# A change to a kernel

A Trainium2 kernel in raw Bass. Each change is traced through the code before it is run; then its result is given, and at the end why.

## The inputs

From the reference program:

~~~python
kernel_name = 'mk_flamingo_gated_d2_seqx_r4_1784e0'
~~~

The reference program's inputs, by name, type and shape:

~~~text
x: float32 [4, 512, 512]
itok_BxS_13_99985: int32 [4, 512]
ctx_2048: float32 [4, 512, 512]
g_xattn: float32 [2]
g_ffn: float32 [2]
L0_ffn_w_gate: float32 [2048, 512]
L0_ffn_w_up: float32 [2048, 512]
L0_ffn_w_down: float32 [512, 2048]
L1_xattn_gamma: float32 []
L1_ffn_gate_w: float32 [512, 64]
L1_ffn_bias: float32 [64]
L1_ffn_w_gate: float32 [64, 512, 192]
L1_ffn_w_up: float32 [64, 512, 192]
L1_ffn_w_down: float32 [64, 192, 512]
L1_ffn_ws_gate: float32 [512, 192]
L1_ffn_ws_up: float32 [512, 192]
L1_ffn_ws_down: float32 [192, 512]
~~~

## The kernel

This version passes the check below. Parts that the changes do not touch are left out, as marked.

~~~python
from contextlib import ExitStack, contextmanager
import numpy as np
import concourse.bass as bass
from concourse import mybir
F32 = mybir.dt.float32
BF16 = mybir.dt.bfloat16
FP8 = mybir.dt.float8e4
F32R = mybir.dt.float32r
I32 = mybir.dt.int32
I16 = mybir.dt.int16
ALU = mybir.AluOpType
ACT = mybir.ActivationFunctionType
AX = mybir.AxisListType
P = 128
D = 512
B, S = 4, 512
T = B * S
NT = T // P
KD = D // P
EPS = 1e-5
VOCAB = 25000
E0 = 4
SLOTS = NT + E0 - 1
# ... lines 24 to 26 left out
BLK = 32
# ... lines 28 to 43 left out
ROWS = T + CAP
RW = D + E1
def need(eng, sem, value):
    if isinstance(value, int) and value <= 0:
        return
    eng.wait_ge(sem, value)
# ... lines 50 to 52 left out
    def __init__(self, eng, sem, done=0):
        self.eng, self.sem, self.fixed = eng, sem, done
        self.turn, self.per = None, 0
    def link(self, ins, plain=False):
        ins.then_inc(self.sem, 1)
        self.fixed += 1
        self.eng.wait_ge(self.sem, self.fixed if self.turn is None else self.turn * self.per + self.fixed)
        if plain:
            stand(self.eng)
        return ins
# ... lines 63 to 71 left out
def build(nc, x, ids, ctx, g_xattn, g_ffn, w_gate, w_up, w_down, gamma, gate_w, bias,
# ... lines 73 to 77 left out
    gain = nc.dram_tensor("gain", [T + SLOTS * P, D], F32, kind="Internal").ap()
    rows = nc.dram_tensor("rows", [ROWS, RW], F32, kind="Internal").ap()
    odd_sum = nc.dram_tensor("odd_sum", [ROWS, D], F32, kind="Internal").ap()
    with ExitStack() as st:
        def sb(name, shape, dt=F32):
            return st.enter_context(nc.sbuf_tensor(name, shape, dt))
        def sem(name):
            return st.enter_context(nc.semaphore(name))
# ... lines 86 to 91 left out
        X = sb("X", [P, NT, D])
        CT = sb("CT", [P, B, KD, S])
        SLAB = sb("SLAB", [P, 48 * 256])
# ... lines 95 to 99 left out
        neg_half = sb("neg_half", [P, 1])
# ... lines 101 to 122 left out
        x_in = sem("x_in")
        ids_in, g_in = sem("ids_in"), sem("g_in")
# ... lines 125 to 136 left out
        y_stored = [sem(f"y_stored{r}") for r in range(2)]
# ... lines 138 to 194 left out
        gain_v = gain[0:T, :].rearrange("(i p) d -> p i d", p=P)
        PARTS = ((0, 1), (1, 4), (4, 8), (8, NT))
        def blocks(a, n=BLK):
            return a.rearrange("p (b n) -> p b n", n=n)
        def spread(a, n=BLK):
            return a.unsqueeze(2).to_broadcast([a.shape[0], a.shape[1], n])
# ... lines 201 to 204 left out
        def live(i, shift, low=0, high=NT):
            return not isinstance(i, int) or low <= i + shift < high
        yg_in = [sem(f"yg_in{r}") for r in range(4)]
        x1_ready, rstd1_ready, hinv_ready, hy_ready, hc_ready, qh_ready = (
            sem(n) for n in ("x1_ready", "rstd1_ready", "hinv_ready", "hy_ready", "hc_ready", "qh_ready"))
        hn_ready = sem("hn_ready")
# ... lines 211 to 216 left out
        NBH, NBI = D // BLK, HI // BLK
        hn = arena(2 * D).rearrange("p (r d) -> p r d", r=2)
        hy = arena(D)
        hmax = arena(NBH)
        hm = arena(2 * NBH).rearrange("p (r n) -> p r n", r=2)
        hinv = arena(NBH)
        hc = arena(D // 4, FP8)
        qh = arena(D, BF16).rearrange("p (r d) -> p r d", r=2)
# ... lines 225 to 243 left out
        AHEAD = 4
        R1 = 8
        st1 = arena(R1 * 6).rearrange("p (r n) -> p r n", r=R1)
        mv1 = arena(R1 * 2).rearrange("p (r n) -> p r n", r=R1)
        rs1 = arena(R1 * 2).rearrange("p (r n) -> p r n", r=R1)
# ... lines 249 to 257 left out
        stats3_ready, rstd3_ready, zero2_set, spare_stored, sw_in, bias_in = (
            sem(n) for n in ("stats3_ready", "rstd3_ready", "zero2_set", "spare_stored", "sw_in", "bias_in"))
# ... lines 260 to 265 left out
        pv_done, x_added, x3_ready = (sem(n) for n in ("pv_done", "x_added", "x3_ready"))
# ... lines 267 to 281 left out
        zero2 = arena(RW)
# ... lines 283 to 294 left out
        PW = 7
# ... lines 296 to 314 left out
        def load_pair(sp, t, read=None, used_up=None):
            gate_up, down = spots[t % PW]
            for n in range(2):
                need(sp, read, 2 * (t - PW) + n + 1)
                for g, view in enumerate((ew_gate_v, ew_up_v)):
                    dst = gate_up[:, KD * F1 * (2 * n + g):KD * F1 * (2 * n + g + 1)]
                    sp.dma_start(dst, view[:, 2 * t + n, :]).then_inc(ew_in[t % PW][0], 16)
            need(sp, used_up, t - PW + 1)
            sp.dma_start(down, ew_down_v[:, t, :]).then_inc(ew_in[t % PW][0], 16)
        def row_deviations(pool, own, g):
            four = slice(4 * g, 4 * g + 4)
            pool.wait_ge(stats3_ready, g + 1)
            own.link(pool.tensor_scalar(rstd[:, four], mv[:, four, 1], EPS, None, ALU.add))
            pool.tensor_tensor(rstd[:, four], rstd[:, four], neg_half[:, 0:1].to_broadcast([P, 4]), ALU.pow).then_inc(rstd3_ready, 1)
        xn_ready, xn_turned, xnt_out = (sem(n) for n in ("xn_ready", "xn_turned", "xnt_out"))
        xn_stored, XN0 = k_in, 16 * NT // 4
        lg_done, lg_out, lg_turned, score_ready = sem("lg_done"), sem("lg_out"), sem("lg_turned"), sem("score_ready")
# ... lines 332 to 340 stand in the diff
        GEC = GROUPS + TOPG
        used[0] = 0
        scores_sb = arena(NE).rearrange("p (i e) -> p i e", e=E1)
# ... lines 344 to 353 left out
        sh = arena(KD * D).rearrange("p (n d) -> p n d", n=KD)
        hs = [ct_flat[:, 2 * T + NE:2 * T + NE + SW], ct_flat[:, 3 * T + NE:3 * T + NE + SW]]
# ... lines 356 to 362 left out
        keys = xnb.rearrange("p r d -> p (r d)")[:, 0:T // 2]
        sc_b = ct_flat[:, 0:NE].rearrange("p (i e) -> p i e", e=E1)
        tmp = ct_flat[:, NE:2 * NE].rearrange("p (i e) -> p i e", e=E1)
        lgb = ct_flat[:, 2 * T - 2 * D:2 * T].rearrange("p (r d) -> p r d", r=2)
        both = ct_flat[0:CAP, T:T + 2 * E1].rearrange("p (h e) -> p h e", h=2)
        list_c = ct_flat[0:CAP, T + 2 * E1:T + 3 * E1]
        selw = ct_flat[:, 2 * T:2 * T + NE].rearrange("p (i e) -> p i e", e=E1)
        keyt_flat = ct_flat[:, 3 * T:3 * T + NE]
        keyt = keyt_flat.rearrange("p (n h e) -> p h n e", h=2, e=E1)
        half_lists = ct_flat[:, NE:NE + CAP]
        emp = ct_flat[0:CAP, T + 3 * E1:T + 5 * E1].rearrange("p (n e) -> p n e", n=2)
# ... lines 374 to 379 stand in the diff
            return 2 * g + m + 1
        TURN = (0, 1, 4, 5)
        def rest_of(a):
# ... lines 383 to 385 left out
        GR, OR, PAIRS = 8, 6, E1 // 2
        g_in6 = [sem(f"gathered{r}") for r in range(GR)]
        added = [sem("even_added"), sem("odd_added")]
# ... lines 389 to 401 stand in the diff
        sg = arena(2 * F1).rearrange("p (r f) -> p r f", r=2)
        h6 = arena(4 * F1).rearrange("p (r n f) -> p r n f", r=2, n=2)
        assert used[0] <= SHARED
# ... lines 405 to 408 left out
        def gate_up_of(e):
            return spots[e // 2 % PW][0][:, 2 * KD * F1 * (e % 2):2 * KD * F1 * (e % 2 + 1)].rearrange("p (n k f) -> p n k f", n=2, k=KD)
        def down_of(t):
            return spots[t % PW][1].rearrange("p (m d) -> p m d", m=3)
        with nc.Block() as block:
            @block.sync
            def _(sp):
# ... lines 416 to 420 left out
                sp.dma_start(idi[0:NT, :], ids_v).then_inc(ids_in, 16)
                for b in range(B):
                    sp.dma_start(X[:, 4 * b:4 * b + 4, :], ctx_v[:, 4 * b:4 * b + 4, :]).then_inc(c_in[b], 16)
                load_w(0)
                sp.dma_start(gates[:, 0:2], g_xattn.rearrange("(a n) -> a n", a=1).to_broadcast([P, 2])).then_inc(g_in, 16)
                sp.dma_start(gates[:, 2:4], g_ffn.rearrange("(a n) -> a n", a=1).to_broadcast([P, 2])).then_inc(g_in, 16)
                sp.dma_start(gam[:, :], gamma.rearrange("(a n) -> a n", a=1).to_broadcast([P, 1])).then_inc(g_in, 16)
                sp.wait_ge(h_in[0], 16)
                load_w(1)
                for j in range(SLOTS):
                    if j in TILED and tile_at(j) + 2 < NT:
                        load_w(tile_at(j) + 2)
                    if 1 <= j <= NT // 2:
                        need(sp, c_turned, NT)
                        sp.dma_start(X[:, 2 * j - 2:2 * j, :], x_v[:, 2 * j - 2:2 * j, :]).then_inc(x_in, 16)
                def turn_i(i, h):
                    sp.wait_ge(iq_ready, 2 * i + h + 1)
                    need(sp, down_done, i)
                    sp.wait_ge(halves_in[h], HALVES0 + 16 * i)
                    sp.dma_start_transpose(IT[:, HI * h:HI * (h + 1)].rearrange("p (k s) -> p k s", s=P),
                                           qi[:, i % 2, h, :]).then_inc(halves_in[h], 16)
                def turn_q(i):
                    sp.wait_ge(qh_ready, i + 1)
                    need(sp, gu_done, 4 * i - 4)
                    sp.wait_ge(queries_in, QUERIES0 + 16 * (i - 1))
                    sp.dma_start_transpose(QT[:, i % 2, :].rearrange("p (k s) -> p k s", s=P), qh[:, i % 2, :]).then_inc(queries_in, 16)
                for i in range(NT):
                    if i:
                        turn_i(i - 1, 0)
# ... lines 450 to 455 stand in the diff
                sp.wait_ge(gu_done, 4 * NT)
                sp.wait_ge(down_done, NT)
                for t in range(2):
                    load_pair(sp, t)
# ... lines 460 to 463 left out
                sp.dma_start(biasb, bias.rearrange("(a n) -> a n", a=1).to_broadcast([P, E1])).then_inc(bias_in, 16)
# ... lines 465 to 467 left out
                for h in range(2):
                    sp.dma_start(wsd[h * FR:(h + 1) * FR, 1, :], sw_down[P:F1, :]).then_inc(sw_in, 16)
                sp.wait_ge(zero2_set, 1)
# ... lines 471 to 508 stand in the diff
                own.link(pool.memset(ident[:, :], 0.0))
                own.link(pool.affine_select(out=ident[:, :], in_=ident[:, :], compare_op=ALU.not_equal, fill=1.0,
# ... lines 511 to 516 left out
                pool.memset(neg_half[:, :], -0.5).then_inc(made, 1)
# ... lines 518 to 525 left out
                def gather(j):
                    need(pool, h_turned, j - HR + 1)
                    pool.indirect_dma_start(hin[:, j % HR, :], None, x_rows,
                                            bass.IndirectOffsetOnAxis(ap=token[:, j:j + 1], axis=0)).then_inc(h_in[j % HR], 16)
                def deviation(j):
                    r = j % 4
                    pool.wait_ge(h_stats, j + 1)
                    own.link(pool.tensor_scalar(hrs[:, r, 0:1], hmv[:, r, 1:2], EPS, None, ALU.add))
                    own.link(pool.tensor_tensor(hrs[:, r, 0:1], hrs[:, r, 0:1], neg_half[:, 0:1], ALU.pow))
                    pool.tensor_scalar(hrs[:, r, 1:2], hmv[:, r, 0:1], hrs[:, r, 0:1], -1.0, ALU.mult, ALU.mult).then_inc(h_rstd, 1)
                def normal(n):
                    pool.wait_ge(winv_ready, n + 1)
                    need(pool, wu_ready, n - 1)
                    pool.tensor_tensor(blocks(wy[:, n % 2, :]), blocks(wraw[:, n % 2, :]), spread(winv[:, n % 4, :]),
                                       ALU.mult).then_inc(wy_ready, 1)
# ... lines 541 to 547 left out
                def scatter(j):
# ... lines 549 to 551 left out
                    pool.indirect_dma_start(gain, bass.IndirectOffsetOnAxis(ap=target[:, j:j + 1], axis=0),
                                            ysb[:, j % 2, :], None).then_inc(y_stored[j % 2], 16)
                for j in range(SLOTS):
# ... lines 555 to 562 left out
                    if j + HR < SLOTS:
                        gather(j + HR)
                for n in REST[1:]:
                    normal(n)
                scatter(SLOTS - 1)
# ... lines 568 to 574 stand in the diff
                    if i < AHEAD:
                        pool.wait_ge(x1_ready, i + n)
                    else:
                        pool.wait_ge(entered, ENTERED0 + i + n - AHEAD)
                    need(pool, hn_ready, i + n - R1)
                    own.link(pool.tensor_scalar(rs1[:, r:r + n, 0], mv1[:, r:r + n, 1], EPS, None, ALU.add))
                    own.link(pool.tensor_tensor(rs1[:, r:r + n, 0], rs1[:, r:r + n, 0], neg_half[:, 0:1].to_broadcast([P, n]), ALU.pow))
                def offset_x(i, n):
                    r = i % R1
                    own.link(pool.tensor_tensor(rs1[:, r:r + n, 1], mv1[:, r:r + n, 0], rs1[:, r:r + n, 0], ALU.mult))
                    pool.tensor_scalar(rs1[:, r:r + n, 1], rs1[:, r:r + n, 1], -1.0, None, ALU.mult).then_inc(rstd1_ready, 1)
                def normal_h(i):
                    pool.wait_ge(hinv_ready, i + 1)
                    need(pool, hc_ready, i)
                    pool.tensor_tensor(blocks(hy), blocks(hn[:, i % 2, :]), spread(hinv), ALU.mult).then_inc(hy_ready, 1)
                def back_h(i, par):
                    pool.wait_ge(hc_ready, i + 1)
                    if i == 2:
                        pool.wait_ge(qh_turned, 1)
                    elif i > 2:
                        pool.wait_ge(queries_in, QUERIES0 + 16 * (i - 2))
                    pool.tensor_tensor(blocks(qh[:, par, :]), blocks(hc), spread(hm[:, par, :]), ALU.mult).then_inc(qh_ready, 1)
                def normal_i(i, h, par):
                    pool.wait_ge(iinv_ready, i * 2 + (h + 1))
                    need(pool, ic_ready, i * 2 + (h - 1))
                    pool.tensor_tensor(blocks(iy[:, h, :]), blocks(inter[:, par, h, :]), spread(iinv[:, h, :]),
                                       ALU.mult).then_inc(iy_ready, 1)
                def back_i(i, h, par):
                    pool.wait_ge(ic_ready, i * 2 + (h + 1))
                    if i >= 2:
# ... lines 605 to 615 stand in the diff
                def step(i, par):
                    if live(i, -1):
                        back_i(i - 1, 1, 1 - par)
                    if live(i, 1):
                        back_h(i + 1, 1 - par)
                    if i % 2 and i + AHEAD < NT:
                        deviation_x(i + AHEAD - 1, 2)
                        offset_x(i + AHEAD - 1, 2)
                    if live(i, 0):
                        normal_i(i, 0, par)
                    if live(i, 2):
                        normal_h(i + 2)
# ... lines 628 to 633 left out
                def query_deviations(g):
# ... lines 635 to 638 left out
                    own.link(pool.tensor_scalar(rstd[:, tiles], mv[:, tiles, 1], EPS, None, ALU.add))
                    own.link(pool.tensor_tensor(rstd[:, tiles], rstd[:, tiles],
                                                neg_half[:, 0:1].to_broadcast([P, 4]), ALU.pow))
                    pool.tensor_scalar(rstd[:, tiles], rstd[:, tiles], SCALE, None, ALU.mult).then_inc(rstd2_ready, 1)
# ... lines 643 to 646 left out
                for s in range(STEPS4):
# ... lines 648 to 650 left out
                    for h in range(2):
                        last = pool.tensor_tensor(prob[s % 4][:, h, :], prob[s % 4][:, h, :],
                                                  rec[:, s % 4, h:h + 1].to_broadcast([P, D]), ALU.mult)
                    last.then_inc(p_ready, 1)
                    if s == 0:
                        pool.memset(zero2, 0.0).then_inc(zero2_set, 1)
# ... lines 657 to 659 left out
                own.link(pool.iota(keyi, pattern=[[-P, NT]], base=T, channel_multiplier=-1))
                own.link(pool.iota(rowi, pattern=[[0, 1]], base=T, channel_multiplier=1))
# ... lines 662 to 666 left out
                def shared_product(g):
                    for m in range(2):
                        pool.wait_ge(ssil_ready, up_count(g, m))
                        pool.wait_ge(ub_ready, up_count(g, m))
# ... lines 671 to 684 stand in the diff
                    pool.indirect_dma_start(xg[0:CAP, e % GR, :], None, rows,
                                            bass.IndirectOffsetOnAxis(ap=idx[0:CAP, e:e + 1], axis=0)).then_inc(g_in6[e % GR], 16)
                def add(e):
                    need(pool, added[e % 2], e // 2 * 16)
                    pool.wait_ge(o_ready, e + 1)
                    pool.indirect_dma_start((out, odd_sum)[e % 2], bass.IndirectOffsetOnAxis(ap=idx[0:CAP, e:e + 1], axis=0),
                                            ob[0:CAP, e % OR, :], None, compute_op=ALU.add).then_inc(added[e % 2], 16)
                pool.wait_ge(idx_ready, 1)
# ... lines 693 to 710 stand in the diff
                    add(e)
                    if e + GR + 2 < E1:
                        gather(e + GR + 2)
# ... lines 714 to 724 stand in the diff
                own.link(dve.memset(scan[:, :, 0:PAD, :], 0.0))
                dve.wait_ge(ids_in, 16)
                dve.tensor_copy(idf[0:NT, :], idi[0:NT, :]).then_inc(idf_ready, 1)
                dve.wait_ge(id_turned, 1)
                own.link(dve.tensor_copy(tid, bank(0)[:, 0:NT]))
                for n, low in enumerate(BOUNDS):
                    own.link(dve.tensor_scalar(ge[:, n, :], tid, float(low), None, ALU.is_ge))
                own.link(dve.tensor_scalar(hot[:, :, 0], tid, float(BOUNDS[0]), None, ALU.is_lt))
                own.link(dve.tensor_tensor(hot[:, :, 1], ge[:, 0, :], ge[:, 1, :], ALU.subtract))
                own.link(dve.tensor_tensor(hot[:, :, 2], ge[:, 1, :], ge[:, 2, :], ALU.subtract))
                dve.tensor_copy(hot[:, :, 3], ge[:, 2, :]).then_inc(hot_ready, 1)
                dve.wait_ge(iota_set, 3)
                own.link(dve.tensor_scalar(cnt[:, 12:12 + SLOTS + 1], iota_f[:, 0:SLOTS + 1], float(P), None, ALU.mult))
# ... lines 738 to 741 left out
                while stride < NT:
                    own.link(dve.tensor_tensor(scan[:, 1 - a, PAD:], scan[:, a, PAD:], scan[:, a, PAD - stride:PAD + NT - stride], ALU.add))
# ... lines 744 to 746 left out
                own.link(dve.tensor_tensor(cmp, total.unsqueeze(2).to_broadcast([P, E0, NT]),
                                           cnt[:, 12:12 + NT].unsqueeze(1).to_broadcast([P, E0, NT]), ALU.is_gt))
# ... lines 749 to 767 left out
                dve.tensor_tensor(picks[:, :, 1, :], at_tile, iota_f[:, 0:NT].unsqueeze(2).to_broadcast([P, NT, SLOTS]),
                                  ALU.mult).then_inc(picks_ready, 1)
# ... lines 770 to 777 left out
                dve.scalar_tensor_tensor(out=token, in0=cnt[:, 64:64 + SLOTS], scalar=float(P), in1=bank(3)[:, 0:SLOTS],
                                         op0=ALU.mult, op1=ALU.add).then_inc(token_ready, 1)
# ... lines 780 to 784 left out
                dve.tensor_tensor(target, pads[:, 0, :], token, ALU.add).then_inc(target_ready, 1)
# ... lines 786 to 790 left out
                def scales(n):
# ... lines 792 to 795 left out
                    dve.tensor_scalar(winv[:, n % 4, :].bitcast(I16), wm[:, n % 4, :, 0].bitcast(I16), -1.0, float(254 << 7),
                                      ALU.mult, ALU.add).then_inc(winv_ready, 1)
                def push(n):
                    dve.wait_ge(ws_ready, n + 1)
                    dve.scalar_tensor_tensor(out=wu, in0=ws[:, n % 2, :], scalar=W_BASE, in1=wy[:, n % 2, :],
                                             op0=ALU.add, op1=ALU.add).then_inc(wu_ready, 1)
                def pull(n):
                    dve.wait_ge(wu_ready, n + 1)
                    dve.scalar_tensor_tensor(out=wc[:, n % 2, :], in0=ws[:, n % 2, :], scalar=W_BASE, in1=wu,
                                             op0=ALU.add, op1=ALU.subtract).then_inc(wc_ready, 1)
# ... lines 806 to 809 left out
                    dve.tensor_tensor(twos(wq[:, n % 2, :]), twos(wc[:, n % 2, :]),
                                      wm[:, n % 4].unsqueeze(2).to_broadcast([P, NB3, BLK // 2, 2]), ALU.mult).then_inc(wq_ready, 1)
                def twos(a):
                    return a.rearrange("p (b n two) -> p b n two", n=BLK // 2, two=2)
                def measure(j):
# ... lines 815 to 817 left out
                    dve.bn_aggr(hmv[:, j % 4, :], hst[:, j % 4, :]).then_inc(h_stats, 1)
                def product(j):
                    dve.wait_ge(sil_ready, j + 1)
                    need(dve, a_turned, j - 1)
                    dve.tensor_tensor(prod[:, j % 2, :], sil[:, j % 2, :], bank(2 + j % 2), ALU.mult).then_inc(a_ready, 1)
# ... lines 823 to 851 left out
                def enter(i):
                    dve.wait_ge(yg_in[next(n for n, (low, high) in enumerate(PARTS) if low <= i < high)], 16)
                    own.link(dve.bn_stats(st1[:, i % R1, :], X[:, i, :]))
                    dve.bn_aggr(mv1[:, i % R1, :], st1[:, i % R1, :]).then_inc(x1_ready, 1)
                def measure_h(i, par):
                    dve.wait_ge(hn_ready, i + 1)
                    need(dve, hy_ready, i)
                    need(dve, qh_ready, i - 1)
                    own.link(dve.tensor_reduce(hmax, blocks(hn[:, par, :]), AX.X, ALU.max, apply_absolute_value=True))
                    own.link(dve.tensor_tensor(hm[:, par, :].bitcast(I32), hmax.bitcast(I32), mask_c[:, 0:NBH], ALU.bitwise_and))
                    dve.tensor_tensor(hinv.bitcast(I32), inv_c[:, 0:NBH], hm[:, par, :].bitcast(I32), ALU.subtract).then_inc(hinv_ready, 1)
                def cast_h(i):
                    dve.wait_ge(hy_ready, i + 1)
                    need(dve, qh_ready, i)
                    dve.scalar_tensor_tensor(out=hc, in0=hy, scalar=A_TOP, in1=floor_c.to_broadcast([P, D]),
                                             op0=ALU.min, op1=ALU.max, saturate=False).then_inc(hc_ready, 1)
                def product_i(i, c, par):
# ... lines 869 to 871 left out
                    dve.tensor_tensor(inter[:, par, c // 2, (c % 2) * D:(c % 2 + 1) * D], gsil[:, c % 2, :], bank(2 + c % 2),
                                      ALU.mult).then_inc(inter_ready, 1)
                def measure_i(i, h, par):
# ... lines 875 to 877 left out
                    own.link(dve.tensor_reduce(imax, blocks(inter[:, par, h, :]), AX.X, ALU.max, apply_absolute_value=True))
                    own.link(dve.tensor_tensor(im[:, par, h, :].bitcast(I32), imax.bitcast(I32), mask_c, ALU.bitwise_and))
                    dve.tensor_tensor(iinv[:, h, :].bitcast(I32), inv_c, im[:, par, h, :].bitcast(I32), ALU.subtract).then_inc(iinv_ready, 1)
                def cast_i(i, h):
                    dve.wait_ge(iy_ready, i * 2 + (h + 1))
                    need(dve, iq_ready, i * 2 + (h - 1))
                    dve.scalar_tensor_tensor(out=ic[:, h, :], in0=iy[:, h, :], scalar=A_TOP, in1=floor_c.to_broadcast([P, HI]),
                                             op0=ALU.min, op1=ALU.max, saturate=False).then_inc(ic_ready, 1)
                def leave(i):
                    dve.wait_ge(down_done, i + 1)
                    dve.scalar_tensor_tensor(out=X[:, i, :], in0=bank(7), scalar=tgate[:, 5:6], in1=X[:, i, :],
                                             op0=ALU.mult, op1=ALU.add).then_inc(down_read, 1)
                def measure_x(i):
                    dve.wait_ge(down_read, i + 1)
                    own.link(dve.bn_stats(stats[:, i, :], X[:, i, :]))
                    last = dve.bn_aggr(mv[:, i, :], stats[:, i, :])
                    last.then_inc(x2_ready, 1)
                dve.wait_ge(y_out, SLOTS)
# ... lines 896 to 906 stand in the diff
                    dve.tensor_scalar(qn[:, i % 2, :], X[:, i, :], mv[:, i, 0:1], rstd[:, i:i + 1],
                                      ALU.subtract, ALU.mult).then_inc(q_ready, 1)
                def largest(s):
                    dve.wait_ge(s_done, s + 1)
                    need(dve, e_ready, s - 3)
                    dve.tensor_reduce(nmax[:, s % 4, :], bank(2 * (s % 2), 2).rearrange("p (h d) -> p h d", h=2), AX.X, ALU.max,
# ... lines 913 to 924 left out
                def leave_v(i):
                    dve.wait_ge(pv_done, i + 1)
                    dve.scalar_tensor_tensor(out=X[:, i, :], in0=bank(VBANK), scalar=tgate[:, 4:5], in1=X[:, i, :],
                                             op0=ALU.mult, op1=ALU.add).then_inc(x_added, 1)
                def measured(i):
                    dve.wait_ge(x_added, i + 1)
                    dve.bn_stats(stats[:, i, :], X[:, i, :]).then_inc(x3_ready, 1)
# ... lines 932 to 971 left out
                def row(i):
# ... lines 973 to 977 left out
                    dve.tensor_scalar(xnb[:, i % 8, :], X[:, i, :], mv[:, i, 0:1], rstd[:, i:i + 1],
                                      ALU.subtract, ALU.mult).then_inc(xn_ready, 1)
# ... lines 980 to 983 left out
                for g in range(1, GROUPS4):
                    if g == GROUPS4 - 2:
                        dve.wait_ge(p_turned, 2 * STEPS4)
                        dve.wait_ge(spare_stored, 64)
# ... lines 988 to 1025 left out
                def route(h):
# ... lines 1027 to 1030 left out
                    high, low = most[:, 0:half // 2], most[:, half // 2:half]
# ... lines 1032 to 1063 left out
                    dve.scalar_tensor_tensor(out=keyt[:, h], in0=ext[:, tiles, 0:E1], scalar=-1.5 * BIG, in1=spread(keyc[:, tiles], E1),
                                             op0=ALU.is_le, op1=ALU.mult).then_inc(key_ready, 1)
                def weights(h):
# ... lines 1067 to 1072 left out
                    dve.tensor_tensor(selw[:, tiles], selw[:, tiles], spread(rsum[:, tiles], E1), ALU.mult).then_inc(rw_ready, 1)
# ... lines 1074 to 1089 left out
                own.link(dve.scalar_tensor_tensor(out=list_c, in0=both[:, 0, :], scalar=0.0, in1=bank(7)[0:CAP, 2 * E1:3 * E1],
                                                  op0=ALU.is_equal, op1=ALU.mult))
                own.link(dve.tensor_tensor(list_c, list_c, both[:, 0, :], ALU.add))
                dve.tensor_scalar(emp[:, 0, :], list_c, 0.0, None, ALU.is_equal)
                own.link(dve.tensor_scalar(emp[:, 1, :], list_c, -1.0, float(T), ALU.mult, ALU.add))
                own.link(dve.scalar_tensor_tensor(out=emp[:, 0, :], in0=emp[:, 0, :], scalar=rowf[0:CAP, 0:1],
                                                  in1=emp[:, 1, :], op0=ALU.mult, op1=ALU.add))
                dve.tensor_copy(idx[0:CAP, :], emp[:, 0, :]).then_inc(idx_ready, 1)
                def hidden(e):
# ... lines 1099 to 1102 left out
                    dve.scalar_tensor_tensor(out=h6[0:CAP, t % 2, e % 2, :], in0=bank(2 + e % 2)[0:CAP, F1:2 * F1],
                                             scalar=xg[0:CAP, e % GR, D + e:D + e + 1], in1=sg[0:CAP, e % 2, :],
                                             op0=ALU.mult, op1=ALU.mult).then_inc(h6_ready, 1)
                def hidden_columns(t):
                    dve.wait_ge(h6_turned, t + 1)
                    need(dve, y6_done, t - 1)
                    dve.tensor_copy(hT6[:, t % 2].rearrange("p m c -> p (m c)"), bank(6 + t % 2)[:, 0:3 * CAP]).then_inc(ht6_out, 1)
                def result(e):
                    dve.wait_ge(y6_done, e // 2 + 1)
                    need(dve, added[e % 2], ((e - OR) // 2 + 1) * 16)
# ... lines 1113 to 1119 stand in the diff
                        hidden(2 * t + 2)
                    hidden_columns(t)
                    if t + 1 < PAIRS:
                        hidden(2 * t + 3)
                    result(2 * t)
                    result(2 * t + 1)
                dve.wait_ge(ssil_ready, up_count(GCH - 1, 0))
                dve.tensor_tensor(hs_l[:, 0:D], ssil_l[:, 0:D], bank(1), ALU.mult).then_inc(hs_ready, 1)
# ... lines 1128 to 1134 stand in the diff
                                             op0=ALU.mult, op1=ALU.add).then_inc(sh_ready, 1)
            @block.tensor
            def _(pe):
                def turn_ctx(t):
                    pe.wait_ge(c_in[t // 4], 16)
                    need(pe, ct_out, t - 1)
                    for k in range(KD):
                        last = pe.transpose(bank(4 + t % 2)[:, k * P:(k + 1) * P], X[:, t, k * P:(k + 1) * P], ident[:, :])
# ... lines 1143 to 1219 left out
                def turn_q(i, par):
                    pe.wait_ge(qh_ready, i + 1)
# ... lines 1222 to 1358 left out
                def shared_up(g, m):
                    if g > 0:
                        pe.wait_ge(ssil_ready, up_count(g - 1, m))
                        pe.wait_ge(ub_ready, up_count(g - 1, m))
                    for n in ((0, 2), (1,))[m]:
                        last = hidden_product(pe, (bank(0), bank(6), bank(1)), wsgu, n, lambda k: XG[:, g, k, :])
                    last.then_inc(sgu_done, 1)
                def shared_down(g, two, into, product):
                    pe.wait_ge(hs_ready, 2 * g + 2)
                    for n in range(2):
                        pe.matmul(bank(into[n]), product[:, (2 * two + n) * P:(2 * two + n + 1) * P], wsd[:, 0, :], start=True, stop=False)
                    for n in range(2):
                        rows_n = slice(n * FR, (n + 1) * FR)
                        pe.matmul(bank(into[n]), rest_of(product)[rows_n, two, :], wsd[rows_n, 1, :],
                                  start=False, stop=True).then_inc(sd_done, 1)
# ... lines 1374 to 1408 left out
                def turn_rows(e, k):
                    if k == 0:
                        pe.wait_ge(g_in6[e % GR], 16 * (e // GR) + 16)
# ... lines 1412 to 1422 left out
                def gate_up6(e, turned=None, hidden_of=None):
                    pe.wait_ge(bt_out, e + 1)
                    landed, behind = ew_in[e // 2 % PW]
                    pe.wait_ge(landed, behind + 80 * (e // 2 // PW + 1))
                    need(pe, h6_ready, e - 1)
                    if e < 2:
                        pe.wait_ge(sh_ready, NS)
# ... lines 1430 to 1438 left out
                def down6(t):
                    pe.wait_ge(ht6_out, t + 1)
                    need(pe, o_ready, 2 * t)
                    if t == 0:
                        pe.wait_ge(sh_ready, NS)
# ... lines 1444 to 1448 left out
                    last.then_inc(y6_done, 1)
                pe.wait_ge(ub_ready, up_count(GCH - 2, 0))
# ... lines 1451 to 1467 left out
                pe.wait_ge(ht6_out, PAIRS)
# ... lines 1469 to 1474 left out
            def _(act):
# ... lines 1476 to 1480 left out
                def normal_h(j):
                    r = j % 4
                    act.wait_ge(h_rstd, j + 1)
                    act.activation(hin[:, j % HR, :], hin[:, j % HR, :], ACT.Identity, scale=hrs[:, r, 0:1], bias=hrs[:, r, 1:2]).then_inc(h_ready, 1)
# ... lines 1485 to 1512 left out
                act.wait_ge(g_in, 48)
# ... lines 1514 to 1540 left out
                def normalise_h(i):
                    act.wait_ge(rstd1_ready, deviations_for(i))
                    need(act, hy_ready, i - 1)
                    act.activation(hn[:, i % 2, :], X[:, i, :], ACT.Identity, scale=rs1[:, i % R1, 0:1],
                                   bias=rs1[:, i % R1, 1:2]).then_inc(hn_ready, 1)
                def qt(i, par):
                    act.wait_ge(qh_turned, i + 1)
                    need(act, gu_done, i * 4 - 4)
                    act.activation(QT[:, par, :], bank(5).bitcast(BF16)[:, 0:D], ACT.Copy).then_inc(qt_out, 1)
# ... lines 1550 to 1561 left out
                def enter(i):
                    act.wait_ge(yg_in[next(n for n, (low, high) in enumerate(PARTS) if low <= i < high)], 16)
                    if i >= R1:
                        act.wait_ge(rstd1_ready, deviations_for(i - R1))
                    act.wait_ge(entered, ENTERED0 + i - AHEAD)
                    act.wait_ge(x2_measured, X20 + max(0, i - AHEAD - 3))
                    mean_and_variance(X[:, i, :], mv1[:, i % R1, :]).then_inc(entered, 1)
                def measure_x(i):
                    act.wait_ge(down_read, i + 1)
                    act.wait_ge(x2_measured, X20 + i)
                    act.wait_ge(entered, ENTERED0 + min(i + 4, NT - AHEAD))
                    mean_and_variance(X[:, i, :], mv[:, i, :]).then_inc(x2_measured, 1)
                def step(i, par):
                    silu_g(i, 0)
                    if live(i, 2):
                        normalise_h(i + 2)
# ... lines 1578 to 1580 left out
                    if live(i, -3):
                        measure_x(i - 3)
                    if i == 0:
# ... lines 1584 to 1592 stand in the diff
                    act.wait_ge(max_ready, s + 1)
                    need(act, p_turned, 2 * (s - 4) + 2)
                    need(act, rec_ready, s - 3)
# ... lines 1596 to 1613 left out
                act.activation(rsum[:, 0:1], neg_half[:, 0:1], ACT.Sigmoid)
                def columns_out(low, high):
                    for i in range(low, high):
# ... lines 1617 to 1633 left out
                def shared_hidden(g, m):
                    act.wait_ge(sgu_done, up_count(g, m))
                    if g > 0:
                        act.wait_ge(hs_ready, up_count(g - 1, m))
                    if m == 0:
                        act.activation(ssil[:, 0:D], bank(0), ACT.Silu).then_inc(ssil_ready, 1)
                        act.activation(ub[:, 0:D], bank(1), ACT.Copy).then_inc(ub_ready, 1)
                    else:
                        for odd in range(2):
                            last = act.activation(rest_of(ssil)[odd * FR:(odd + 1) * FR], tiles_of(bank(6)[0:FR, :], odd), ACT.Silu)
                        last.then_inc(ssil_ready, 1)
                        for odd in range(2):
                            last = act.activation(rest_of(ub)[odd * FR:(odd + 1) * FR], tiles_of(bank(6)[FR:2 * FR, :], odd), ACT.Copy)
                        last.then_inc(ub_ready, 1)
                def shared_out(g):
# ... lines 1649 to 1655 stand in the diff
                    act.activation(keys[:, h * D:(h + 1) * D], bank(2 + h), ACT.Copy).then_inc(key_out, 1)
                shared_hidden(0, 0)
                shared_hidden(0, 1)
# ... lines 1659 to 1684 left out
                act.wait_ge(sgu_done, up_count(GCH - 1, 0))
                act.activation(ssil_l[:, 0:D], bank(0), ACT.Silu).then_inc(ssil_ready, 1)
                act.wait_ge(sgu_done, up_count(GCH - 1, 1))
                for odd in range(2):
                    last = act.activation(rest_of(ssil_l)[odd * FR:(odd + 1) * FR], tiles_of(bank(6)[0:FR, :], odd), ACT.Silu)
                last.then_inc(ssil_ready, 1)
# ... lines 1691 to 1693 left out
                last.then_inc(ub_ready, 1)
# ... lines 1695 to 1710 left out
~~~

## The check

Each version is built for the chip and then run in the instruction-level simulator with its race detector on. The run must end, and the outputs must be finite and agree with the reference within bounds. A version can fail by a data race, a semaphore race, a deadlock, NaN or inf, wrong values, a read of memory that it has not written, or a refusal by the build. The simulator fills memory that was never written with NaN and refuses most reads of bytes that still belong to an earlier tile.

## Change 1, to the kernel above

~~~diff
--- before.py
+++ after.py
@@ -332,9 +332,10 @@
         rw_ready, rw_stored, key_ready, key_turned, key_out = (
             sem(n) for n in ("rw_ready", "rw_stored", "key_ready", "key_turned", "key_out"))
         list_ready, list_turned, idx_ready, iota2_set = sem("list_ready"), sem("list_turned"), sem("idx_ready"), sem("iota2_set")
-        sgu_done, ssil_ready, ub_ready, hs_ready, sd_done, sh_ready, acc_ready = (
-            sem(n) for n in ("sgu_done", "ssil_ready", "ub_ready", "hs_ready", "sd_done", "sh_ready", "acc_ready"))
-        acc_stored = [sem(f"acc_stored{r}") for r in range(3)]
+        sgu_done, ssil_ready, ub_ready, hs_ready, sd_done, sh_ready = (
+            sem(n) for n in ("sgu_done", "ssil_ready", "ub_ready", "hs_ready", "sd_done", "sh_ready"))
+        x_stored, STORED0 = ids_in, 16
+        sh_stored = [sem(f"sh_stored{r}") for r in range(KD)]
         BIG = 1e30
         NE = NT * E1
         SEC = E1 + 2
@@ -374,6 +375,7 @@
         XG = xnt_flat.rearrange("p (g k s) -> p g k s", g=B, k=KD)
         out_v = out[0:T, :].rearrange("(i p) d -> p i d", p=P)
         rows_v = rows[0:T, :].rearrange("(i p) d -> p i d", p=P)
+        odd_v = odd_sum[0:T, :].rearrange("(i p) d -> p i d", p=P)
         GCH = T // D
         NS = NT - KD
         def up_count(g, m):
@@ -389,13 +391,15 @@
         row_turned, bt_out, gu6_done, sil6_ready, h6_ready, h6_turned, ht6_out, y6_done, o_ready, merged = (
             sem(n) for n in ("row_turned", "bt_out", "gu6_done", "sil6_ready", "h6_ready", "h6_turned", "ht6_out", "y6_done",
                              "o_ready", "merged"))
-        odd_in, shared_added = sem("odd_in"), sem("shared_added")
+        odd_in, shared_stored = sem("odd_in"), sem("shared_stored")
+        even_in, EVEN0 = g_in, 48
         used[0] = 0
         xg = arena(GR * RW).rearrange("p (r d) -> p r d", r=GR)
         assert used[0] <= ROUTE
         used[0] = 0
         ssil_l, ub_l, hs_l = arena(SW), arena(D // 2), arena(SW)
         odd_l = SLAB[:, 0:KD * D].rearrange("p (n d) -> p n d", n=KD)
+        even_l = SLAB[:, KD * D:2 * KD * D].rearrange("p (n d) -> p n d", n=KD)
         assert used[0] <= ROUTE
         used[0] = ROUTE
         bT = arena(2 * KD * CAP).rearrange("p (r k c) -> p r k c", r=2, k=KD)
@@ -450,6 +454,9 @@
                         turn_i(i - 1, 1)
                     if i + 1 < NT:
                         turn_q(i + 1)
+                sp.wait_ge(y_stored[0], 16 * ((SLOTS + 1) // 2))
+                sp.wait_ge(y_stored[1], 16 * (SLOTS // 2))
+                sp.dma_start(hn[:, 1, :], gain_v[:, 0, :]).then_inc(yg_in[0], 16)
                 sp.wait_ge(iy_ready, 2 * NT - 2)
                 for i in range(4):
                     sp.dma_start(keys4[:, i, :], ctx_v[:, i, :]).then_inc(k_in[i], 16)
@@ -471,38 +478,41 @@
                 sp.dma_start(rows[T:ROWS, :], zero2[0:CAP, :]).then_inc(spare_stored, 16)
                 sp.dma_start(out[T:ROWS, :], zero2[0:CAP, 0:D]).then_inc(spare_stored, 16)
                 sp.dma_start(odd_sum[T:ROWS, :], zero2[0:CAP, 0:D]).then_inc(spare_stored, 16)
-                sp.dma_start(odd_sum[0:T, :].rearrange("(i p) d -> p i d", p=P),
-                             zero2[:, 0:D].unsqueeze(1).to_broadcast([P, NT, D])).then_inc(spare_stored, 16)
+                sp.dma_start(odd_sum[NS * P:T, :].rearrange("(i p) d -> p i d", p=P),
+                             zero2[:, 0:D].unsqueeze(1).to_broadcast([P, KD, D])).then_inc(spare_stored, 16)
                 sp.wait_ge(spare_stored, 64)
                 for t in range(NT // 2):
                     sp.wait_ge(xn_ready, 2 * t + 2)
                     r = 2 * (t % 4)
                     sp.dma_start(rows_v[:, 2 * t:2 * t + 2, 0:D], xnb[:, r:r + 2, :]).then_inc(xn_stored[t % 4], 16)
-                for i in range(NS, NT):
-                    sp.dma_start(out_v[:, i, :], X[:, i, :]).then_inc(acc_stored[2], 16)
+                    sp.wait_ge(x_added, 2 * t + 2)
+                    sp.dma_start(out_v[:, 2 * t:2 * t + 2, :], X[:, 2 * t:2 * t + 2, :]).then_inc(x_stored, 16)
+                sp.wait_ge(x_stored, STORED0 + 16 * NT // 2)
+                load_pair(sp, 2)
+                load_pair(sp, 3)
                 sp.wait_ge(rw_ready, 2)
                 sp.dma_start(rows_v[:, :, D:RW], selw).then_inc(rw_stored, 16)
                 for i in range(NS):
-                    sp.wait_ge(acc_ready, i + 1)
-                    sp.dma_start(out_v[:, i, :], X[:, i, :]).then_inc(acc_stored[(i + 4) // 8], 16)
+                    sp.wait_ge(sh_ready, i + 1)
+                    sp.dma_start(odd_v[:, i, :], sh[:, i % KD, :]).then_inc(sh_stored[i % KD], 16)
                     if i == 3:
-                        sp.wait_ge(acc_stored[0], 64)
-                        load_pair(sp, 2)
                         sp.wait_ge(sgu_done, 2 * (GCH - 1))
                         load_pair(sp, 4)
-                    if i == NS - 1:
-                        sp.wait_ge(acc_stored[1], 128)
-                        load_pair(sp, 3)
                 sp.wait_ge(idx_ready, 1)
                 sp.wait_ge(rw_stored, 16)
                 sp.wait_ge(sd_done, NS)
-                sp.wait_ge(acc_stored[2], 64)
                 sp.wait_ge(g_in6[GR - 1], 16)
                 for t in range(5, PAIRS):
                     load_pair(sp, t, gu6_done, y6_done)
                 sp.wait_ge(gu6_done, 2 * (PAIRS // PW * PW) + 2)
+                sp.wait_ge(y6_done, PAIRS // PW * PW + 1)
+                sp.wait_ge(added[0], 16 * PAIRS)
+                sp.dma_start(even_l, out[NS * P:T, :].rearrange("(n p) d -> p n d", p=P)).then_inc(even_in, 16)
                 sp.wait_ge(added[1], 16 * PAIRS)
                 sp.dma_start(odd_l, odd_sum[NS * P:T, :].rearrange("(n p) d -> p n d", p=P)).then_inc(odd_in, 16)
+                for n in range(KD):
+                    sp.wait_ge(sh_ready, NS + n + 1)
+                    sp.dma_start(out_v[:, NS + n, :], odd_l[:, n, :]).then_inc(shared_stored, 16)
             @block.gpsimd
             def _(pool):
                 own = steps(pool, "pool")
@@ -568,7 +578,7 @@
                 pool.wait_ge(x_in, 16 * (NT // 2))
                 pool.wait_ge(y_stored[0], 16 * ((SLOTS + 1) // 2))
                 pool.wait_ge(y_stored[1], 16 * (SLOTS // 2))
-                for n, (low, high) in enumerate(PARTS):
+                for n, (low, high) in enumerate(PARTS[1:], 1):
                     pool.dma_start(X[:, low:high, :], gain_v[:, low:high, :], accum_op=ALU.add).then_inc(yg_in[n], 16)
                 def deviation_x(i, n):
                     r = i % R1
@@ -605,11 +615,11 @@
                         pool.wait_ge(halves_in[h], HALVES0 + 16 * (i - 1))
                     pool.tensor_tensor(blocks(qi[:, par, h, :]), blocks(ic[:, h, :]), spread(im[:, par, h, :]),
                                        ALU.mult).then_inc(iq_ready, 1)
-                for i in range(2):
-                    deviation_x(i, 1)
-                    offset_x(i, 1)
-                normal_h(0)
-                back_h(0, 0)
+                pool.wait_ge(x1_ready, 1)
+                own.link(pool.tensor_scalar(rs1[:, 0, 0:1], mv1[:, 0, 1:2], EPS, None, ALU.add))
+                pool.tensor_tensor(rs1[:, 0, 0:1], rs1[:, 0, 0:1], neg_half[:, 0:1], ALU.pow).then_inc(rstd1_ready, 1)
+                deviation_x(1, 1)
+                offset_x(1, 1)
                 deviation_x(2, 2)
                 offset_x(2, 2)
                 normal_h(1)
@@ -671,14 +681,8 @@
                         need(pool, sd_done, g * 4 - 4)
                         cols = (slice(0, D), slice(D, SW))[m]
                         pool.tensor_tensor(hs[g % 2][:, cols], ssil[:, cols], ub[:, cols], ALU.mult).then_inc(hs_ready, 1)
-                def into_x(i):
-                    pool.wait_ge(sh_ready, i + 1)
-                    pool.tensor_tensor(X[:, i, :], X[:, i, :], sh[:, i % KD, :], ALU.add).then_inc(acc_ready, 1)
-                shared_product(0)
-                for g in range(GCH - 2):
-                    shared_product(g + 1)
-                    for i in range(4 * g, 4 * g + 4):
-                        into_x(i)
+                for g in range(GCH - 1):
+                    shared_product(g)
                 def gather(e):
                     need(pool, row_turned, e - GR + 1)
                     need(pool, h6_ready, e - GR + 1)
@@ -693,18 +697,11 @@
                 pool.wait_ge(rw_stored, 16)
                 for r in range(4):
                     pool.wait_ge(xn_stored[r], XN0 + 16 * NT // 8)
-                gather(0)
-                gather(1)
-                into_x(NS - 4)
-                into_x(NS - 3)
-                gather(2)
-                gather(3)
-                into_x(NS - 2)
-                into_x(NS - 1)
-                for e in range(4, GR):
+                for e in range(GR):
                     gather(e)
-                for r in range(3):
-                    pool.wait_ge(acc_stored[r], (64, 128, 64)[r])
+                pool.wait_ge(x_stored, STORED0 + 16 * NT // 2)
+                for r in range(KD):
+                    pool.wait_ge(sh_stored[r], 16 * NS // KD)
                 for e in range(GR, GR + 2):
                     gather(e)
                 for e in range(E1):
@@ -714,11 +711,8 @@
                 for n in range(2):
                     pool.wait_ge(added[n], 16 * PAIRS)
                 pool.dma_start(out[0:NS * P, :], odd_sum[0:NS * P, :], accum_op=ALU.add, max_dma_last_dim=4 * 4 * D).then_inc(merged, 16)
-                for n in range(0, KD, 2):
-                    pool.wait_ge(sh_ready, NS + n + 2)
-                    pool.dma_start(out_v[:, NS + n:NS + n + 2, :], odd_l[:, n:n + 2, :], accum_op=ALU.add).then_inc(shared_added, 16)
                 pool.wait_ge(merged, 16)
-                pool.wait_ge(shared_added, 16 * KD // 2)
+                pool.wait_ge(shared_stored, 16 * KD)
             @block.vector
             def _(dve):
                 own = steps(dve, "dve")
@@ -896,11 +890,27 @@
                 own.link(dve.memset(mask_c, EXP_MASK))
                 own.link(dve.memset(inv_c, int(MX_INV)))
                 own.link(dve.memset(floor_c, -A_TOP))
-                for i in range(AHEAD):
-                    enter(i)
-                for i in range(2):
-                    measure_h(i, i)
-                    cast_h(i)
+                def first_tile():
+                    dve.wait_ge(yg_in[0], 16)
+                    dve.wait_ge(x_in, 16 * (NT // 2))
+                    own.link(dve.tensor_tensor(X[:, 0, :], X[:, 0, :], hn[:, 1, :], ALU.add))
+                    own.link(dve.bn_stats(st1[:, 0, :], X[:, 0, :]))
+                    dve.bn_aggr(mv1[:, 0, :], st1[:, 0, :]).then_inc(x1_ready, 1)
+                    dve.wait_ge(x1_ready, 1)
+                    dve.wait_ge(rstd1_ready, 1)
+                    dve.tensor_scalar(hn[:, 0, :], X[:, 0, :], mv1[:, 0, 0:1], rs1[:, 0, 0:1], ALU.subtract, ALU.mult).then_inc(hn_ready, 1)
+                    measure_h(0, 0)
+                    dve.wait_ge(hinv_ready, 1)
+                    dve.tensor_tensor(blocks(hy), blocks(hn[:, 0, :]), spread(hinv), ALU.mult).then_inc(hy_ready, 1)
+                    cast_h(0)
+                    dve.wait_ge(hc_ready, 1)
+                    dve.tensor_tensor(blocks(qh[:, 0, :]), blocks(hc), spread(hm[:, 0, :]), ALU.mult).then_inc(qh_ready, 1)
+                first_tile()
+                enter(1)
+                enter(2)
+                measure_h(1, 1)
+                enter(3)
+                cast_h(1)
                 def queries(i):
                     dve.wait_ge(rstd2_ready, i // 4 + 1)
                     need(dve, s_done, CH * (i - 1))
@@ -1113,7 +1123,8 @@
                     dve.tensor_copy(ob[0:CAP, e % OR, :], bank(4 + e % 2)[0:CAP, :]).then_inc(o_ready, 1)
                 hidden(0)
                 hidden(1)
-                dve.wait_ge(acc_ready, NS)
+                for r in range(KD):
+                    dve.wait_ge(sh_stored[r], 16 * NS // KD)
                 dve.wait_ge(sd_done, NS)
                 for t in range(PAIRS):
                     if t + 1 < PAIRS:
@@ -1128,7 +1139,9 @@
                 dve.wait_ge(ssil_ready, up_count(GCH - 1, 1))
                 dve.wait_ge(ub_ready, 2 * GCH - 1)
                 dve.tensor_tensor(hs_l[:, D:SW], ssil_l[:, D:SW], ub_l, ALU.mult).then_inc(hs_ready, 1)
+                dve.wait_ge(even_in, EVEN0 + 16)
                 dve.wait_ge(odd_in, 16)
+                own.link(dve.tensor_tensor(odd_l, odd_l, even_l, ALU.add))
                 for n in range(KD):
                     dve.wait_ge(sd_done, NS + n + 1)
                     dve.scalar_tensor_tensor(out=odd_l[:, n, :], in0=bank((2, 3, 4, 5)[n]), scalar=tgate[:, 3:4], in1=odd_l[:, n, :],
@@ -1584,9 +1597,8 @@
                         enter(AHEAD)
                     if live(i, AHEAD + 1):
                         enter(i + AHEAD + 1)
-                normalise_h(0)
+                qt(0, 0)
                 normalise_h(1)
-                qt(0, 0)
                 for i in range(NT):
                     step(i, i % 2)
                 def exps(s):
@@ -1649,7 +1661,7 @@
                     for n in range(4):
                         i = 4 * g + n
                         act.wait_ge(sd_done, i + 1)
-                        need(act, acc_ready, i - 3)
+                        need(act, sh_stored[n], 16 * g)
                         act.activation(sh[:, n, :], bank((4, 5, 2, 3)[n]), ACT.Copy, scale=tgate[:, 3:4]).then_inc(sh_ready, 1)
                 def keys_out(h):
                     act.wait_ge(key_turned, h + 1)
~~~

### Trace

**Step 1. The diff, hunk by hunk.**
- Names: `acc_ready` and `acc_stored` go. `x_stored, STORED0 = ids_in, 16` reuses a semaphore, and `sh_stored[0..3]` is new.
- Views: `odd_v` over `odd_sum`, and `even_l` over `SLAB[:, 2048:4096]`. `even_in, EVEN0 = g_in, 48` and `shared_stored` are added.
- SP, early: after the `for i in range(NT)` turn loop come two `y_stored` waits and a load of `gain_v[:, 0, :]` into `hn[:, 1, :]`, incrementing `yg_in[0]`.
- SP, late: `odd_sum` is zeroed only for its last KD tiles. X is stored to `out` in pairs, `sh` is stored to `odd_v`, pair loads 2 and 3 move, and `even_l` and `odd_l` loads and four final stores are added.
- Pool: the accumulating load of part 0 is dropped (`PARTS[1:]`). The prologue for tile 0 shrinks to one `rs1` column, and `into_x` goes.
- Vector: `first_tile()` takes over tile 0. The tail adds `even_l` to `odd_l`.
- ACT: `normalise_h(0)` is removed and `qt(0, 0)` goes first. `shared_out` waits on `sh_stored[n]`.

**Step 2. Reused semaphores and constants.** NT = 2048/128 = 16, KD = 4, NS = 12, GCH = 4. `ids_in` gets 16 from the `idi` load, then 8 stores of 16. `STORED0 + 16 * NT // 2` is 16 + 128 = 144, so the full count matches. `g_in` gets 3 x 16 = 48 at the start, and `EVEN0 + 16` = 64 matches the one `even_l` load. `spare_stored` gets four DMAs of 16, which is the 64 waited for.

**Step 3. `sh` ring.** SP stores `sh[:, i % KD, :]` after `sh_ready >= i + 1`, for i = 0..11, so each `sh_stored[r]` ends at 48, and `16 * NS // KD` = 48. ACT refills slot n for group g after `need(act, sh_stored[n], 16 * g)`: g = 0 passes, g = 1 asks for 16, g = 2 for 32. Each slot has its own semaphore and at most one store in flight, so a full multiple of 16 means that the store has ended. The removed `acc_ready` wait is replaced here.

**Step 4. Zeroing and covering of `odd_sum`.** Rows 0..1535 are now written by the 12 `sh` stores, rows 1536..2047 by zeros, and the spare rows by zeros. Pool holds the later adds behind all four `sh_stored` waits and the `x_stored` wait, and those waits stand before `add(e)` in its program. `sp.wait_ge(spare_stored, 64)` precedes the later SP work. Nothing unwritten is left in the table.

**Step 5. Who now feeds tile 0 of part 0?** `PARTS` starts with `(0, 1)`. Pool's loop now runs n = 1, 2, 3, so its DMAs increment only `yg_in[1]` to `yg_in[3]`. The only remaining printed increment of `yg_in[0]` is SP's `sp.dma_start(hn[:, 1, :], gain_v[:, 0, :]).then_inc(yg_in[0], 16)`. `yg_in` is a list of fresh semaphores, `sem(f"yg_in{r}")`, with no starting count.

**Step 6. Bytes in `hn[:, 1, :]`.** Vector reads it in `first_tile` after `dve.wait_ge(yg_in[0], 16)`, and the next writer of that slot is ACT's `normalise_h(1)`. That waits on `rstd1_ready`, whose later increments by Pool need `x1_ready` 2, that is `enter(1)`, behind the reading add on Vector. The data in that slot is therefore safe, provided that the load is issued in time.

**Step 7. Is the load issued in time?** SP executes its waits in program order. Ahead of the new lines stands:
`for i in range(NT): if i: turn_i(i - 1, 0) ... if i + 1 < NT: turn_q(i + 1)`.
The added lines are indented one level less than the loop's body and precede `sp.wait_ge(iy_ready, 2 * NT - 2)`, so they run after the loop's last trip, i = 15.
First trip, i = 0: `turn_q(1)` begins with `sp.wait_ge(qh_ready, 2)`. The `qh_ready` semaphore is fresh, and its value is 0 at this point.

**Step 8. Who brings `qh_ready` to 2?** The printed incrementers are the last line of `first_tile` (count 1) and Pool's `back_h(i, ...)`. `back_h` waits `hc_ready >= i + 1`, and `hc_ready` comes only from `cast_h` on Vector. `cast_h(0)` is inside `first_tile`, and `cast_h(1)` comes after it in the same stream.
`first_tile` opens with `dve.wait_ge(yg_in[0], 16)`, ahead of every one of these.
Pool cannot go round it: its new prologue waits `pool.wait_ge(x1_ready, 1)`, and `x1_ready` is incremented by `first_tile` and by the `enter` calls after it.

**Step 9. The cycle.** SP waits for `qh_ready` 2 in trip 0. That needs `first_tile` to finish and `cast_h(1)` to run. `first_tile` waits for `yg_in[0]` 16. That increment belongs to a DMA that SP issues only after 15 further calls of `turn_q` and all calls of `turn_i`. Could another queue supply it? In the earlier version Pool issued part 0 itself, independent of SP, and that line is the one removed. The cycle closes with no timing in it. ACT joins it at `qt(0, 0)`, which waits `qh_turned` 1, and that follows `qh_ready` on the PE through `turn_q`'s `pe.wait_ge(qh_ready, i + 1)`.

**Step 10. Remaining places, briefly.** `even_l` and `odd_l` are filled behind `gu6_done`, `y6_done` and both `added` counts. Which `spots` share SLAB is in lines left out. The final stores wait `sh_ready` NS + n + 1, and Pool waits `shared_stored` 64 = 4 x 16. The operands that `first_tile` itself names, apart from those inside `measure_h` and `cast_h`, are SBUF tiles with `[P, 1]` scalars, legal on VectorE by the Trainium skill's page on that engine. None of this is reached.

**Step 11. Weighing.** The one fault found is certain on every schedule: SP stands at `qh_ready >= 2`, Vector at `yg_in[0] >= 16`, and Pool at `x1_ready >= 1`. The earlier phases should run, and then everything should stop before the first dense tile. No race or wrong value can come ahead of it on the printed lines. The forecast is a deadlock.

Verdict before the run: it deadlocks (chance of passing: 3 in 100).

### Result

The version deadlocked.

~~~text
DeadlockException: Deadlock detected!
simulate(): machine quiescent with 26 timeline(s) still parked — deadlock:
  core 0 I-1021: parked on SemWait { wait: SyncWait { sync_type: semaphore, id: 156, ant_name: Some("x1_ready"), wait_mode: sem_ge_imm, wait_value: Some(1), wait_reg: None }, receive_overhead_ns: 35 }
  core 0 I-10923: parked on SemWait { wait: SyncWait { sync_type: semaphore, id: 163, ant_name: Some("qh_turned"), wait_mode: sem_ge_imm, wait_value: Some(1), wait_reg: None }, receive_overhead_ns: 8 }
[cut]
~~~

## Trying a fix

Step 9 found this cycle. The printed part of the message shows two of its parties: Pool's prologue parked on `x1_ready` 1, and ACT's `qt(0, 0)` on `qh_turned` 1. The load feeding `yg_in[0]` has to be issued before SP's first `turn_q(1)`.

~~~diff
--- before.py
+++ after.py
@@ -449,4 +449,7 @@
                     sp.wait_ge(queries_in, QUERIES0 + 16 * (i - 1))
                     sp.dma_start_transpose(QT[:, i % 2, :].rearrange("p (k s) -> p k s", s=P), qh[:, i % 2, :]).then_inc(queries_in, 16)
+                sp.wait_ge(y_stored[0], 16 * ((SLOTS + 1) // 2))
+                sp.wait_ge(y_stored[1], 16 * (SLOTS // 2))
+                sp.dma_start(hn[:, 1, :], gain_v[:, 0, :]).then_inc(yg_in[0], 16)
                 for i in range(NT):
                     if i:
@@ -455,7 +458,4 @@
                     if i + 1 < NT:
                         turn_q(i + 1)
-                sp.wait_ge(y_stored[0], 16 * ((SLOTS + 1) // 2))
-                sp.wait_ge(y_stored[1], 16 * (SLOTS // 2))
-                sp.dma_start(hn[:, 1, :], gain_v[:, 0, :]).then_inc(yg_in[0], 16)
                 sp.wait_ge(iy_ready, 2 * NT - 2)
                 for i in range(4):
~~~

The load then depends only on the finished scatters, so `first_tile` can bring `qh_ready` to 1, and Pool's `back_h(1, ...)` can bring it to 2 for SP. The counts stay the same. The new risk is the bytes of `hn[:, 1, :]`, likely shared with the earlier phase, whose last uses must lie behind both `y_stored` counts. The tail, never reached so far, could also hide a second fault. Both seem less likely than a pass. Chance of passing: 86 in 100.

The patched version passed the check.

The run confirms that the early load ends the deadlock and, in the simulator, that nothing else failed; the patched version was not run on a chip. The patch cures the fault and gives up no part of the change. "depends only on the finished scatters" is too narrow: SP's earlier waits, such as `need(sp, c_turned, NT)`, also stand before the load. The sharing of `hn`'s bytes was a guess at left-out lines, and "must lie behind both `y_stored` counts" is too strict: a last use behind any of SP's earlier waits would be ordered before the load as well.

## Why change 1 failed

The deciding rule comes from the code: a wait must not precede, on its own stream, the only instruction that leads to its increment. Before the change Pool itself loaded part 0, behind waits on `x_in` and `y_stored`, which need nothing from SP's `turn_q` loop. A chip would hang too, since the Trainium skill's page on debugging hangs names unsatisfiable semaphore waits as a cause; not run.

The trace in hindsight. The forecast was right. Steps 7 to 9 decided it, with step 8 tracing `qh_ready` back to `first_tile`.

Step 1 is false in "`even_l` and `odd_l` loads and four final stores are added": the `odd_l` load is an unchanged line of the diff, and only the `even_l` load and the stores are new.

Step 9 is false in "only after 15 further calls of `turn_q`": the loop makes 15 calls in all, i = 0 to 14, and the blocked one is the first, so 14 are further. It is also too strong in "independent of SP": Pool's load of part 0 stood behind `pool.wait_ge(x_in, 16 * (NT // 2))`, whose loads SP issues, though before its `turn_q` loop.

Step 10 is false in "`even_l` and `odd_l` are filled behind `gu6_done`, `y6_done` and both `added` counts": the `even_l` load is issued behind `added[0]` but ahead of the wait on `added[1]`.

Step 6 leans on `deviations_for`, which is left out. The passing run of the patched version settles, for the simulator only, the doubts of steps 6 and 10 about `hn[:, 1, :]` and the `SLAB` views.

To carry over. When a load moves to another engine's queue, list every wait that precedes it in that queue and follow each to its increments; if any of them can be met only after the load's own increment, the queues deadlock.
